# A change to a kernel

A Trainium2 kernel in raw Bass. Each change is traced through the code before it is run; then its result is given, and at the end why.

## The inputs

The reference program's inputs, by name, type and shape:

~~~text
x: float32 [1, 256, 256]
ctx_768: float32 [1, 4096, 192]
mask_1x1xSxS2_bk0: bool [1, 1, 256, 4096]
L0_xattn_ln_gamma: float32 [256]
L0_xattn_ln_beta: float32 [256]
L0_xattn_Wq: float32 [256, 1024]
L0_xattn_Wkv: float32 [192, 2048]
L0_xattn_Wo: float32 [1024, 256]
L0_xattn_bo: float32 [256]
L0_attn_Wqkv_w: float32 [768, 256]
L0_attn_Wqkv_b: float32 [768]
L0_attn_proj: float32 [24, 16]
L0_attn_out_w: float32 [256, 256]
L0_attn_out_b: float32 [256]
L0_ffn_w_q: float32 [2048, 256]
L0_ffn_keys: float32 [8, 64, 2, 128]
L0_ffn_expert_down: float32 [4096, 256]
L0_ffn_expert_up: float32 [4096, 256]
L0_ffn_norm_w: float32 [256]
L1_xattn_Wq: float32 [256, 256]
L1_xattn_bq: float32 [256]
L1_xattn_Wk: float32 [192, 256]
L1_xattn_bk: float32 [256]
L1_xattn_Wv: float32 [192, 256]
L1_xattn_bv: float32 [256]
L1_attn_wq: float32 [256, 256]
L1_attn_bq: float32 [256]
L1_attn_wk: float32 [256, 256]
L1_attn_bk: float32 [256]
L1_attn_wv: float32 [256, 256]
L1_attn_bv: float32 [256]
L1_attn_wo: float32 [256, 256]
L1_attn_bo: float32 [256]
L1_ffn_W_gate_router: float32 [256, 8]
L1_ffn_expert_bias: float32 [8]
L1_ffn_Wg: float32 [8, 256, 192]
L1_ffn_Wu: float32 [8, 256, 192]
L1_ffn_Wd: float32 [8, 192, 256]
L1_ffn_Wg_s: float32 [256, 192]
L1_ffn_Wu_s: float32 [256, 192]
L1_ffn_Wd_s: float32 [192, 256]
~~~

## The kernel

This version passes the check below. Parts that the changes do not touch are left out, as marked.

~~~python
from contextlib import ExitStack
import numpy as np
import concourse.bass as bass
from concourse import mybir
STAGES = 6
ACT = mybir.ActivationFunctionType
ALU = mybir.AluOpType
AX = mybir.AxisListType
F32 = mybir.dt.float32
F32R = mybir.dt.float32r
BF16 = mybir.dt.bfloat16
U32 = mybir.dt.uint32
I32 = mybir.dt.int32
U8 = mybir.dt.uint8
P = 128
T = 256
TT = T // P
D = 256
DC = D // P
# ... lines 20 to 22 left out
NBLK = S2 // BLK
# ... lines 24 to 26 left out
LH, LM = 16, 24
EXPERTS = 4096
ET = EXPERTS // P
EH, NK = 8, 64
GS = 16
# ... lines 32 to 37 stand in the diff
ROWS = ["L0_xattn_bo", "L0_attn_v_b", "L0_attn_out_b", "L1_attn_bv", "L1_attn_bo"]
class Chain:
    def __init__(self, eng, sem):
        self.eng, self.sem, self.n = eng, sem, 0
    def __call__(self, ins):
        self.n += 1
        ins.then_inc(self.sem, 1)
        self.eng.wait_ge(self.sem, self.n)
def build(nc, a, out):
    with ExitStack() as ctx:
        def sb(name, shape, dt=F32):
            return ctx.enter_context(nc.sbuf_tensor(name, shape, dt))
        def at_end(name, shape, back):
            return nc.alloc_sbuf_tensor_at(name, shape, F32R, offset=nc.sbuf_base - 4 * back)
        def sem(name):
            return ctx.enter_context(nc.semaphore(name))
        bank = [ctx.enter_context(nc.psum_tensor(f"bank{i}", [P, 512], F32)) for i in range(8)]
        ident = sb("ident", [P, P])
        turns = sb("turns", [P, XH])
        ones = sb("ones", [P, P])
        x_res = sb("x_res", [P, TT, D])
        xn = sb("xn", [P, TT, D])
# ... lines 60 to 70 left out
            return columns[:, k:k + 1]
        def row(name):
            k = ROWS.index(name) * D
# ... lines 74 to 81 stand in the diff
            return keys_in_u[:, (h - 8) * BLK:(h - 7) * BLK] if h < XH - 1 else keys_in_qT[:, :]
        v_blk = region_a[:, 4096:8192].rearrange("p (t n) -> p t n", t=KT_PER)
        wkv = region_a[:, 8192:12288].rearrange("p (c n) -> p c n", c=2)
        wq = region_a[:, 12288:14336].rearrange("p (c n) -> p c n", c=2)
        o_acc = region_g[:, 0:2048].rearrange("p (t n) -> p t n", t=TT)
        prob = region_g[:, 2048:4096].rearrange("p (b t k) -> p b t k", b=2, t=TT)
        probT = region_g[:, 4096:6144].rearrange("p (b t k) -> p b t k", b=2, t=TT)
        mask_w = region_g[:, 6144:8192]
        oT = region_g[:, 2048:4096].rearrange("p (c n) -> p c n", c=8)
        wo = sb("wo", [P, 8, D])
        qT = sb("qT", [P, 8, T])
        keys_in_qT = at_end("keys_in_qT", [P, BLK], 8 * T)
        qT_flat = qT[:, :, :].rearrange("p m q -> p (m q)")
        region_u = sb("region_u", [P, 8192])
        keys_in_u = at_end("keys_in_u", [P, 7 * BLK], 8192 - 4224)
        region_d = sb("region_d", [P, 8192])
# ... lines 98 to 107 left out
        def part(region, at, size):
            return region[:, at:at + size]
# ... lines 110 to 113 left out
        fq = part(region_a, 4096, 1024).rearrange("p (t h m) -> p t h m", t=TT, h=LH)
        fk = part(region_a, 5120, 1024).rearrange("p (t h m) -> p t h m", t=TT, h=LH)
        fqT = part(region_a, 6144, 1024).rearrange("p (c n) -> p c n", c=4)
        fkT = part(region_a, 7168, 1024).rearrange("p (c n) -> p c n", c=4)
        mixed0 = part(region_a, 8192, 4096).rearrange("p (h i) -> p h i", h=LH)
        mixed1 = part(region_a, 12288, 2048).rearrange("p (h i) -> p h i", h=LH)
        s2 = part(region_g, 0, 1024).rearrange("p (b t k) -> p b t k", b=2, t=TT)
        p2 = part(region_g, 1024, 1024).rearrange("p (b t k) -> p b t k", b=2, t=TT)
        p2T = part(region_g, 2048, 1024).rearrange("p (b k) -> p b k", b=2)
        v2 = part(region_g, 3072, TT * LH * 32).rearrange("p (t h d) -> p t h d", t=TT, h=LH)
        lin = part(region_g, 4672, TT * D).rearrange("p (t h d) -> p t h d", t=TT, h=LH)
# ... lines 125 to 138 stand in the diff
        hidden = region_g[:, :].rearrange("p (h t) -> p h t", h=ET)
        hot_lo = part(region_a, 0, GS * P).bitcast(BF16).rearrange("p (b l s) -> p b l s", b=2, s=GS)
        hot_hi = part(region_a, 2048, 3 * GS * ET).bitcast(BF16).rearrange("p (b w h s) -> p b w h s", b=2, w=3, s=GS)
# ... lines 142 to 147 left out
        top = part(region_a, 5632, TT * 2 * EH * 8).rearrange("p (t g k) -> p t g k", t=TT, g=2 * EH)
        top_i = part(region_a, 5888, TT * 2 * EH * 8).bitcast(U32).rearrange("p (t g k) -> p t g k", t=TT, g=2 * EH)
        top_f = part(region_a, 6144, TT * 2 * EH * 8).rearrange("p (t g k) -> p t g k", t=TT, g=2 * EH)
# ... lines 151 to 184 left out
        w5 = wo[:, :, :].rearrange("p c n -> p (c n)").rearrange("p (w c n) -> p w c n", w=4, c=DC)
        q5T = part(region_g, 0, 512).rearrange("p (c n) -> p c n", c=DC)
        k5T = part(region_g, 512, 512).rearrange("p (c n) -> p c n", c=DC)
        v5 = part(region_g, 1024, 512).rearrange("p (t n) -> p t n", t=TT)
        s5 = part(region_g, 1536, 512).rearrange("p (t n) -> p t n", t=TT)
        p5 = part(region_g, 2048, 512).rearrange("p (t n) -> p t n", t=TT)
        p5T = part(region_g, 2560, 512)
        keep5 = part(region_g, 6016, 512).rearrange("p (t n) -> p t n", t=TT)
        fill5 = part(region_g, 6528, 512).rearrange("p (t n) -> p t n", t=TT)
# ... lines 194 to 206 stand in the diff
        qk_bias = sb("qk_bias", [P, 8])
        q_ls = sb("q_ls", [P, TT, LH])
        k_ls = sb("k_ls", [P, TT, LH])
        k_max = sb("k_max", [P, LH])
        k_stab = sb("k_stab", [P, LH])
        nm2 = sb("nm2", [P, TT, LH])
        sum2 = sb("sum2", [P, TT, LH])
        stat = sb("stat", [P, 4, TT, LH])
        ctx_a = sb("ctx_a", [P, BLK])
        ctx_b = sb("ctx_b", [P, BLK])
        ctx_b_rest = at_end("ctx_b_rest", [P, BLK], BLK)
# ... lines 218 to 232 left out
        x_in, weights_in, mask_in, small_in, wkv_in, wo_in = (
            sem(n) for n in ("x_in", "weights_in", "mask_in", "small_in", "wkv_in", "wo_in"))
        ctx_landed, ctx_free = sem("ctx_landed"), sem("ctx_free")
        dve_step, act_step = sem("dve_step"), sem("act_step")
        consts_set = sem("consts_set")
        blocks_seen, blocks_counted, range_set = sem("blocks_seen"), sem("blocks_counted"), sem("range_set")
        xn_ready, xnT_psum, xnT_ready = sem("xn_ready"), sem("xnT_psum"), sem("xnT_ready")
        q_psum, q_ready = sem("q_psum"), sem("q_ready")
        wkv_upper_set, wkv_split, ctx_split, q_split, q_twice, k_upper_set, k_split, ctx_upper_set = (
            sem(n) for n in ("wkv_upper_set", "wkv_split", "ctx_split", "q_split", "q_twice", "k_upper_set", "k_split",
                             "ctx_upper_set"))
        bias_ready, k_psum, v_psum, v_ready = (
            sem(n) for n in ("bias_ready", "k_psum", "v_psum", "v_ready"))
        s_ready, nm_blk_ready, nm_ready, diff_ready, prob_ready, alpha_ready = (
            sem(n) for n in ("s_ready", "nm_blk_ready", "nm_ready", "diff_ready", "prob_ready", "alpha_ready"))
        pT_psum, pT_ready0, pT_ready1, o_psum, o_added = (
            sem(n) for n in ("pT_psum", "pT_ready0", "pT_ready1", "o_psum", "o_added"))
        l_scaled, run_kept = sem("l_scaled"), sem("run_kept")
        o_normed, oT_psum, oT_ready, y_psum, x_ready = (
            sem(n) for n in ("o_normed", "oT_psum", "oT_ready", "y_psum", "x_ready"))
        var_ready, rstd_ready = sem("var_ready"), sem("rstd_ready")
        stored = sem("stored")
        late_w_in, ctxT_in, ctx_rows_in, masks5_in, moe_in, moe_small_in = (
            sem(n) for n in ("late_w_in", "ctxT_in", "ctx_rows_in", "masks5_in", "moe_in", "moe_small_in"))
        q4_psum, q4_ready, qk4_psum, qk4_ready = (
            sem(n) for n in ("q4_psum", "q4_ready", "qk4_psum", "qk4_ready"))
        s4_psum, nm4_ready, diff4_ready, p4_ready, alpha4_ready, p4T_psum, p4T_ready0, p4T_ready1, o4_psum, o4_added = (
            sem(n) for n in ("s4_psum", "nm4_ready", "diff4_ready", "p4_ready", "alpha4_ready", "p4T_psum",
                             "p4T_ready0", "p4T_ready1", "o4_psum", "o4_added"))
        v5_ready = sem("v5_ready")
        o4_normed, o4T_psum, o4T_ready, ones4_set = (
            sem(n) for n in ("o4_normed", "o4T_psum", "o4T_ready", "ones4_set"))
# ... lines 265 to 270 stand in the diff
        up_in = sem("up_in")
        sim_in, experts_in, wsim_psum, wsim_ready, iota_in = (
            sem(n) for n in ("sim_in", "experts_in", "wsim_psum", "wsim_ready", "iota_in"))
        sim_psum, down_psum, gelu_ready, chosen_ready, chosenT_psum = (
            sem(n) for n in ("sim_psum", "down_psum", "gelu_ready", "chosen_ready", "chosenT_psum"))
        hit_ready, hot_ready, mixw_psum, hidden_ready = (
            sem(n) for n in ("hit_ready", "hot_ready", "mixw_psum", "hidden_ready"))
        lin_in, norm_done = sem("lin_in"), sem("norm_done")
        qk2_psum, q2_ready, k2_ready, v2_psum, v2_ready = (
            sem(n) for n in ("qk2_psum", "q2_ready", "k2_ready", "v2_psum", "v2_ready"))
        fq_psum, fk_psum, k_maxed, k_stab_ready, fq_arg, fk_arg, fq_ready, fk_ready = (
            sem(n) for n in ("fq_psum", "fk_psum", "k_maxed", "k_stab_ready", "fq_arg", "fk_arg", "fq_ready", "fk_ready"))
        k2_diag_zero, k2_diag_in, fq_diag_zero, fq_diag_in, pvT_ready, hvT_ready, turned_psum = (
            sem(n) for n in ("k2_diag_zero", "k2_diag_in", "fq_diag_zero", "fq_diag_in", "pvT_ready", "hvT_ready",
                             "turned_psum"))
        s2_psum, s2_ready, p2_ready, p2T_psum, p2T_ready, pv2_psum = (
            sem(n) for n in ("s2_psum", "s2_ready", "p2_ready", "p2T_psum", "p2T_ready", "pv2_psum"))
        fT_psum, fqT_ready, fkT_ready, mix_psum, mix_ready, hv_psum = (
            sem(n) for n in ("fT_psum", "fqT_ready", "fkT_ready", "mix_psum", "mix_ready", "hv_psum"))
        gap_ready, gap_exp, att_ready, attT_psum, attT_ready = (
            sem(n) for n in ("gap_ready", "gap_exp", "att_ready", "attT_psum", "attT_ready"))
# ... lines 292 to 302 left out
        def layer_norm(dve, step, src, dst, after=None, meanwhile=None):
# ... lines 304 to 309 left out
            nc.vector.tensor_scalar(var[:, :], mv[:, :, 1], EPS_OF_NORM[norms[0]], None, ALU.add).then_inc(var_ready, 1)
# ... lines 311 to 347 left out
        def _(sp):
# ... lines 349 to 351 left out
            sp.dma_start(ident[:, :], a["ident"]).then_inc(small_in, 16)
# ... lines 353 to 361 left out
            first = sp.value_load(rng_i[0:1, 0:1], min_val=0, max_val=NBLK - 1)
# ... lines 363 to 368 left out
            with sp.Fori(0, n_blocks) as i:
                sp.wait_ge(ctx_free, i + 1)
                load_block(within(sp, first + i))
            sp.dma_start(wo[:, :, :], a["Wo"].rearrange("(c p) n -> p c n", p=P)).then_inc(wo_in, 16)
            for dst, name in ((wqk2, "wqk2"), (wv2, "wv2"), (wo2, "wo2")):
                sp.dma_start(dst, a[name].rearrange("(c p) n -> p c n", p=P)).then_inc(lin_in, 16)
            for dst, name in ((proj, "proj"), (minus_half, "minus_half"), (mixT, "mixT"), (qk_bias[:, :], "qk_bias")):
# ... lines 376 to 406 stand in the diff
                sp.dma_start(wq4, a["wq4"].rearrange("(c p) n -> p c n", p=P)).then_inc(late_w_in, 16)
                sp.dma_start(wk4T, a["wk4T"].rearrange("(c p) n -> p c n", p=P)).then_inc(late_w_in, 16)
                sp.dma_start(wv4a, a["wv4"][0:P]).then_inc(late_w_in, 16)
# ... lines 410 to 414 left out
            if STAGES >= 5:
                for w, name in enumerate(("wq5", "wk5", "wv5", "wo5")):
                    sp.dma_start(w5[:, w], a[name].rearrange("(c p) n -> p c n", p=P)).then_inc(late_w_in, 16)
                sp.wait_ge(x_ready, 3)
                sp.dma_start(keep5, a["keep5"].rearrange("p (t n) -> p t n", t=TT)).then_inc(masks5_in, 16)
                sp.dma_start(fill5, a["fill5"].rearrange("p (t n) -> p t n", t=TT)).then_inc(masks5_in, 16)
            if STAGES >= 6:
                sp.dma_start(wr6, a["wr6"].rearrange("(c p) n -> p c n", p=P)).then_inc(moe_small_in, 16)
                sp.dma_start(ebias6, a["ebias6"].partition_broadcast(P)).then_inc(moe_small_in, 16)
                sp.dma_start(iota6, a["iota"][:, 0:MOE]).then_inc(moe_small_in, 16)
                sp.dma_start(owner6, a["owner6"]).then_inc(moe_small_in, 16)
# ... lines 426 to 429 left out
                sp.dma_start(wd6[0:FALL - full * P, full], a["wd6"][full * P:FALL]).then_inc(moe_in, 16)
            sp.wait_ge(x_ready, STAGES)
# ... lines 432 to 434 left out
        def _(pe):
# ... lines 436 to 521 left out
            for c in range(8):
                for t in range(TT):
                    mm = nc.tensor.transpose(bank[c // 2][:, (c % 2) * T + t * P:(c % 2) * T + (t + 1) * P],
                                             o_acc[:, t, c * P:(c + 1) * P], ident[:, :])
# ... lines 526 to 529 left out
            for t in range(TT):
                dst = bank[4][:, t * D:(t + 1) * D]
                nc.tensor.matmul(dst, lhsT=ones[0:1, :], rhs=row("L0_xattn_bo"), start=True, stop=False)
                for c in range(8):
                    mm = nc.tensor.matmul(dst, lhsT=oT[:, c, t * P:(t + 1) * P], rhs=wo[:, c, :],
                                          start=False, stop=c == 7)
# ... lines 536 to 544 stand in the diff
                                          lhsT=wqk2[:, c, m * P:(m + 1) * P], rhs=xnT[:, c, :],
                                          start=c == 0, stop=c == DC - 1)
                if m % 2:
                    mm.then_inc(qk2_psum, 1)
            for t in range(TT):
                dst = bank[6][:, t * D:(t + 1) * D]
                nc.tensor.matmul(dst, lhsT=ones[0:1, :], rhs=row("L0_attn_v_b"), start=True, stop=False)
# ... lines 552 to 555 left out
            for x2, sq, ready, psum, first in ((q2T, q2sq, q2_ready, fq_psum, 0), (k2T, k2sq, k2_ready, fk_psum, 2)):
                pe.wait_ge(ready, 5)
# ... lines 558 to 566 left out
            def scores2(h):
                if h >= 2:
                    pe.wait_ge(s2_ready, h - 1)
# ... lines 570 to 572 left out
                mm.then_inc(s2_psum, 1)
            def turn2(h):
# ... lines 575 to 577 left out
                for j in range(TT):
                    for t in range(TT):
                        mm = nc.tensor.transpose(bank[6 + h % 2][:, (2 * j + t) * P:(2 * j + t + 1) * P],
                                                 p2[:, h % 2, t, j * P:(j + 1) * P], ident[:, :])
                mm.then_inc(p2T_psum, 1)
            def head_rows(banks, h):
                return banks[h // 8][32 * (h % 4):32 * (h % 4) + 32, (h // 4 % 2) * T:(h // 4 % 2 + 1) * T]
            def values2(h):
                pe.wait_ge(p2T_ready, h + 1)
                for j in range(TT):
# ... lines 588 to 593 stand in the diff
                if h < LH:
                    scores2(h)
                if 1 <= h <= LH:
# ... lines 597 to 615 stand in the diff
                    pe.wait_ge(mix_ready, 3 * (c - 1))
                for k in range(2):
                    nc.tensor.matmul(bank[own[k]][:, :], lhsT=fkT[:, c, 0:P],
                                     rhs=fq_diag[:, c, 2 * k:2 * k + 2, :].rearrange("p g n -> p (g n)"),
                                     start=True, stop=True).then_inc(mix_psum, 1)
                nc.tensor.matmul(bank[own[2]][:, :], lhsT=fkT[:, c, P:T], rhs=fq_diag[:, c, :, P:T],
                                 start=True, stop=True).then_inc(mix_psum, 1)
# ... lines 623 to 629 left out
            def turn_back(src, first):
                for t in range(TT):
                    for c in range(4):
                        mm = nc.tensor.transpose(bank[first + t][:, c * P:(c + 1) * P], src[:, c, t * P:(t + 1) * P],
                                                 ident[:, :])
# ... lines 635 to 640 stand in the diff
            products(3)
            mixed_values(2)
            turn_back(pvT, 6)
            mixed_values(3)
            pe.wait_ge(hvT_ready, 2)
            turn_back(hvT, 0)
# ... lines 647 to 663 stand in the diff
                        mm = nc.tensor.matmul(bank[2 + 2 * t + half][:, :], lhsT=xnT[:, c, t * P:(t + 1) * P],
                                              rhs=w_sim[:, c, half * 512:(half + 1) * 512],
                                              start=c == 0, stop=c == DC - 1)
                    mm.then_inc(sim_psum, 1)
            pe.wait_ge(experts_in, 32)
            for e in range(ET):
# ... lines 670 to 672 left out
                for c in range(DC):
                    mm = nc.tensor.matmul(bank[(6, 7, 0, 1)[b % 4]][:, (e % 2) * T:(e % 2 + 1) * T],
                                          lhsT=downT[:, c, e * P:(e + 1) * P], rhs=xnT[:, c, :],
# ... lines 676 to 817 left out
            pe.wait_ge(moe_small_in, 64)
# ... lines 819 to 826 left out
            def gate_and_up(m):
# ... lines 828 to 836 left out
                        mm.then_inc(psum, 1)
                if m == 0:
                    pe.wait_ge(w6_ready, 1)
# ... lines 840 to 847 stand in the diff
                n = rows_of(m)
                pe.wait_ge(h6_ready, m + 1)
                for t in range(TT):
                    mm = nc.tensor.matmul(bank[(7, 0)[t]][:, 0:D], lhsT=h6[0:n, m, t * P:(t + 1) * P],
                                          rhs=wd6[0:n, m, :], start=m == 0, stop=m == FT - 1)
                if m == FT - 1:
                    mm.then_inc(y_psum, 1)
            for m in range(FT + 1):
                if m < FT:
# ... lines 857 to 860 left out
        def _(act):
# ... lines 862 to 867 left out
            for j in range(4):
                two = slice(2 * j, 2 * j + 2)
                act.wait_ge(q_psum, j + 1)
                nc.scalar.activation(qT[:, two, :], bank[2 + j][:, :].rearrange("p (m q) -> p m q", m=2),
                                     ACT.Copy, scale=XD ** -0.5).then_inc(q_ready, 1)
# ... lines 873 to 875 left out
                for s in range(2):
                    own, other = slice(64 * s, 64 * s + 64), slice(64 * (1 - s), 64 * (1 - s) + 64)
                    nc.scalar.copy(q_upper[other, two, s, :], qT[own, two, :]).then_inc(q_twice, 1)
            act.wait_ge(range_set, 1)
            n_blocks = act.value_load(rng_i[0:1, 1:2], min_val=1, max_val=NBLK)
            with act.Fori(0, n_blocks) as i:
                base = act.snap(i * XH)
                base8 = act.snap(i * 8)
                for j in range(8):
# ... lines 885 to 888 left out
                    nc.scalar.copy(keys_of(2 * j + 1)[64:128], bank[2 * (j % 2)][64:128, :]).then_inc(k_upper_set, 1)
# ... lines 890 to 902 left out
                def copy_pT(h):
# ... lines 904 to 906 left out
                    nc.scalar.copy(probT[:, h % 2, 1, :], bank[5][:, :]).then_inc(pT_ready1, 1)
# ... lines 908 to 912 left out
            for j in range(0, 4, 2):
                act.wait_ge(oT_psum, j + 1)
                nc.scalar.copy(oT[:, 2 * j:2 * j + 2, :],
                               bank[j][:, :].rearrange("p (m q) -> p m q", m=2)).then_inc(oT_ready, 1)
# ... lines 917 to 922 stand in the diff
                act.wait_ge(qk2_psum, 3 + m // 2)
                ins = nc.scalar.activation(k2T[:, m, :], bank[4 + m // 2][:, (m % 2) * T:(m % 2 + 1) * T], ACT.Identity,
# ... lines 925 to 934 stand in the diff
                    act.wait_ge(p2T_psum, h - 1)
                for t in range(TT):
                    nc.scalar.activation(p2[:, h % 2, t, :], s2[:, h % 2, t, :], ACT.Exp, scale=-1.0,
                                         bias=nm2[:, t, h:h + 1], accum_out=sum2[:, t, h:h + 1]).then_inc(p2_ready, 1)
            def copy_p2T(h):
# ... lines 940 to 942 left out
                nc.scalar.copy(p2T[:, h % 2, :], bank[6 + h % 2][:, :]).then_inc(p2T_ready, 1)
            def two_chunks(b):
                return bank[b][:, :].rearrange("p (c n) -> p c n", c=2)
            for h in range(LH + 1):
                if h < LH:
# ... lines 948 to 962 stand in the diff
                act.wait_ge(hv_psum, 2 * k + 2)
                nc.scalar.copy(hvT[:, 2 * k:2 * k + 2, :], two_chunks((3, 5)[k])).then_inc(hvT_ready, 1)
            act.wait_ge(attT_psum, 1)
            nc.scalar.copy(attT[:, 0, :], bank[0][:, 0:T]).then_inc(attT_ready, 1)
            if STAGES < 3:
# ... lines 968 to 977 stand in the diff
            for b in range(ET // 2):
                act.wait_ge(down_psum, b + 1)
# ... lines 980 to 982 left out
            if STAGES < 4:
# ... lines 984 to 986 left out
            nc.scalar.copy(xnT[:, 0, :], bank[0][:, 0:T]).then_inc(xnT_ready, 1)
            act.wait_ge(qk4_psum, 1)
            nc.scalar.copy(qk_a, bank[3][:, 0:T]).then_inc(qk4_ready, 1)
# ... lines 990 to 1000 left out
            def copy_p4T(u):
# ... lines 1002 to 1004 left out
                nc.scalar.copy(p4T[:, u % 2, 0:512], bank[4][:, :]).then_inc(p4T_ready0, 1)
# ... lines 1006 to 1011 left out
            nc.scalar.copy(o4T_a, bank[0][:, 0:T]).then_inc(o4T_ready, 1)
# ... lines 1013 to 1016 left out
            nc.scalar.copy(xnT[:, 0, :], bank[0][:, 0:T]).then_inc(xnT_ready, 1)
            act.wait_ge(qkv5_psum, 2)
            for m in range(DC):
                nc.scalar.activation(k5T[:, m, :], bank[4][:, m * T:(m + 1) * T], ACT.Identity,
                                     bias=column("L1_attn_bk", m)).then_inc(qkv5_ready, 1)
# ... lines 1022 to 1026 left out
            nc.scalar.copy(attT[:, 0, :], bank[2][:, 0:T]).then_inc(attT_ready, 1)
# ... lines 1028 to 1031 left out
            nc.scalar.copy(xnT[:, 0, :], bank[0][:, 0:T]).then_inc(xnT_ready, 1)
# ... lines 1033 to 1042 left out
        def _(dve):
            step = Chain(dve, dve_step)
            nc.vector.memset(ones[:, :], 1.0).then_inc(consts_set, 1)
# ... lines 1046 to 1078 left out
            nc.vector.tensor_scalar(xnT[:, 1, :], bank[7][:, 0:T], column("L0_xattn_ln_gamma", 1), column("L0_xattn_ln_beta", 1),
                                    ALU.mult, ALU.add).then_inc(xnT_ready, 1)
            dve.wait_ge(wkv_upper_set, 1)
            nc.vector.tensor_copy(wkv_parts[0:64], wkv[0:64, 1, :]).then_inc(wkv_split, 1)
            nc.vector.tensor_tensor(wkv_parts[64:128], wkv[64:128, 1, :], wkv_upper.bitcast(F32),
                                    ALU.subtract).then_inc(wkv_split, 1)
# ... lines 1085 to 1092 left out
            first = dve.value_load(rng_i[0:1, 0:1], min_val=0, max_val=NBLK - 1)
            n_blocks = dve.value_load(rng_i[0:1, 1:2], min_val=1, max_val=NBLK)
            mask_b = mask_w.bitcast(U8).rearrange("p (t k) -> p t k", t=TT)
            with dve.Fori(0, n_blocks) as i:
# ... lines 1097 to 1104 left out
                nc.vector.tensor_scalar(bias_h[:, :, :], mask_b[:, :, bass.ds(at, BLK)], -1.0, -MASKED,
                                        ALU.add, ALU.mult).then_inc(bias_ready, 1)
# ... lines 1107 to 1113 left out
                def maxima(h):
# ... lines 1115 to 1125 left out
                    nc.vector.tensor_tensor(m_diff[:, h, :], nm_new[:, h, :], nm_run[:, h, :],
                                            ALU.subtract).then_inc(diff_ready, 1)
# ... lines 1128 to 1148 left out
                nc.vector.tensor_tensor(l_run[:, :, :], l_run[:, :, :], alpha[:, :, :], ALU.mult).then_inc(l_scaled, 1)
# ... lines 1150 to 1168 left out
            nc.vector.tensor_tensor(x_res[:, :, :], x_res[:, :, :],
                                    bank[4][:, :].rearrange("p (t d) -> p t d", t=TT), ALU.add).then_inc(x_ready, 1)
            dve.wait_ge(x_ready, 1)
# ... lines 1172 to 1181 left out
            for m in range(4):
                dve.wait_ge(qk2_psum, 1 + m // 2)
                nc.vector.tensor_scalar(q2T[:, m, :], bank[2 + m // 2][:, (m % 2) * T:(m % 2 + 1) * T], 0.5,
                                        qk_bias[:, m:m + 1], ALU.mult, ALU.add).then_inc(q2_ready, 1)
            dve.wait_ge(q2_ready, 4)
            nc.vector.tensor_tensor(q2sq, q2T, q2T, ALU.mult).then_inc(q2_ready, 1)
# ... lines 1188 to 1192 left out
            for t in range(TT):
                dve.wait_ge(fq_psum, t + 1)
                step(nc.vector.tensor_reduce(q_ls[:, t, :], features(t), AX.X, ALU.max))
                nc.vector.tensor_tensor(fq[:, t, :, 0:LM], features(t),
                                        q_ls[:, t, :].unsqueeze(2).to_broadcast([P, LH, LM]), ALU.subtract
                                        ).then_inc(fq_arg, 1)
            for t in range(TT):
                dve.wait_ge(fk_psum, t + 1)
# ... lines 1201 to 1204 left out
            for t in range(TT):
                nc.vector.tensor_tensor(fk[:, t, :, 0:LM], features(2 + t),
                                        k_stab[:, :].unsqueeze(2).to_broadcast([P, LH, LM]), ALU.subtract
                                        ).then_inc(fk_arg, 1)
            for h in range(LH):
                dve.wait_ge(s2_psum, h + 1)
                if h >= 2:
                    dve.wait_ge(p2_ready, 2 * h - 2)
                for t in range(TT):
                    ins = nc.vector.tensor_tensor_reduce(s2[:, h % 2, t, :], bank[4 + h % 2][:, t * T:(t + 1) * T],
# ... lines 1215 to 1224 stand in the diff
            ins.then_inc(gap_ready, 1)
            for c in range(4):
                own = (6, 7, 2) if c % 2 == 0 else (0, 1, 4)
                for k in range(2):
                    dve.wait_ge(mix_psum, 3 * c + k + 1)
                    nc.vector.tensor_tensor(mixed0[:, 4 * c + 2 * k:4 * c + 2 * k + 2, :],
                                            bank[own[k]][:, :].rearrange("p (h i) -> p h i", h=2),
                                            mixT[:, 0:T].unsqueeze(1).to_broadcast([P, 2, T]), ALU.mult
                                            ).then_inc(mix_ready, 1)
                dve.wait_ge(mix_psum, 3 * c + 3)
# ... lines 1235 to 1239 left out
            dve.wait_ge(p2_ready, 2 * LH)
# ... lines 1241 to 1264 left out
            nc.vector.tensor_tensor(x_res[:, :, :], x_res[:, :, :],
                                    bank[2][:, :].rearrange("p (t d) -> p t d", t=TT), ALU.add).then_inc(x_ready, 1)
            dve.wait_ge(x_ready, 2)
# ... lines 1268 to 1279 left out
            for t in range(TT):
                nc.vector.tensor_scalar(xn[:, t], xn[:, t], rstd[:, t:t + 1], None, ALU.mult).then_inc(xn_ready, 1)
# ... lines 1282 to 1370 left out
            nc.vector.tensor_tensor(x_res[:, :, :], x_res[:, :, :],
                                    bank[6][:, :].rearrange("p (t d) -> p t d", t=TT), ALU.add).then_inc(x_ready, 1)
            dve.wait_ge(x_ready, 3)
# ... lines 1374 to 1385 left out
            for m in range(DC):
                nc.vector.tensor_scalar(q4T[:, m, :], bank[2][:, m * T:(m + 1) * T], column("L1_xattn_bq", m), None,
                                        ALU.add).then_inc(q4_ready, 1)
# ... lines 1389 to 1409 left out
            def add_values4(u):
# ... lines 1411 to 1413 left out
                nc.vector.scalar_tensor_tensor(o4[:, t, :], o4[:, t, :], alpha4[:, u:u + 1], bank[6 + u % 2][:, 0:CD],
                                               ALU.mult, ALU.add).then_inc(o4_added, 1)
# ... lines 1416 to 1432 left out
            for t in range(TT):
                nc.vector.tensor_scalar(o4[:, t, :], o4[:, t, :], l4[:, t:t + 1], None, ALU.mult).then_inc(o4_normed, 1)
# ... lines 1435 to 1437 left out
            nc.vector.tensor_tensor(x_res[:, :, :], x_res[:, :, :],
                                    bank[2][:, :].rearrange("p (t d) -> p t d", t=TT), ALU.add).then_inc(x_ready, 1)
            dve.wait_ge(x_ready, 4)
# ... lines 1441 to 1446 left out
            for m in range(DC):
                nc.vector.tensor_scalar(q5T[:, m, :], bank[3][:, m * T:(m + 1) * T], column("L1_attn_bq", m),
                                        D ** -0.5, ALU.add, ALU.mult).then_inc(qkv5_ready, 1)
# ... lines 1450 to 1461 left out
            for t in range(TT):
                ins = nc.vector.tensor_scalar(att_flat[:, t], bank[1][:, t * D:(t + 1) * D], l4[:, t:t + 1], None, ALU.mult)
# ... lines 1464 to 1467 left out
            nc.vector.tensor_tensor(x_res[:, :, :], x_res[:, :, :],
                                    bank[4][:, :].rearrange("p (t d) -> p t d", t=TT), ALU.add).then_inc(x_ready, 1)
            dve.wait_ge(x_ready, 5)
            if STAGES < 6:
# ... lines 1472 to 1477 stand in the diff
            dve.wait_ge(router_exp, 1)
            score, biased, best2, chosen1, weight = (r6[:, k, :, 0:MOE] for k in (0, 1, 2, 3, 5))
            step(nc.vector.tensor_scalar(score, score, 1.0, None, ALU.add))
            step(nc.vector.reciprocal(score, score))
            step(nc.vector.tensor_tensor(biased, score, ebias6.unsqueeze(1).to_broadcast([P, TT, MOE]), ALU.add))
# ... lines 1483 to 1492 left out
            for t in range(TT):
                ins = nc.vector.scalar_tensor_tensor(chosen1[:, t], iota6, best2[:, t, 1:2], chosen1[:, t],
                                                     ALU.is_equal, ALU.add)
            step(ins)
            step(nc.vector.tensor_tensor(chosen1, chosen1, score, ALU.mult))
            step(nc.vector.tensor_reduce(r6_s[:, :], chosen1, AX.X, ALU.add))
            step(nc.vector.tensor_scalar(r6_s[:, :], r6_s[:, :], 1e-20, None, ALU.add))
            step(nc.vector.reciprocal(r6_s[:, :], r6_s[:, :]))
            for t in range(TT):
# ... lines 1502 to 1508 stand in the diff
                dve.wait_ge(silu_ready, m + 1)
                step(nc.vector.tensor_tensor(h6[0:n, m, :], bank[5 + m % 2][0:n, 0:T], silu6[0:n, m % 2, :], ALU.mult))
                nc.vector.tensor_tensor(h6[0:n, m, :], bank[5 + m % 2][0:n, T:2 * T], h6[0:n, m, :], ALU.mult
                                        ).then_inc(h6_ready, 1)
            dve.wait_ge(y_psum, 6)
            for t in range(TT):
                ins = nc.vector.tensor_tensor(x_res[:, t], x_res[:, t], bank[(7, 0)[t]][:, 0:D], ALU.add)
            ins.then_inc(x_ready, 1)
        @block.gpsimd
        def _(pool):
            pool.wait_ge(q_split, 8)
            for s in range(2):
                own, other = slice(64 * s, 64 * s + 64), slice(64 * (1 - s), 64 * (1 - s) + 64)
                for half in (own, other):
                    nc.gpsimd.tensor_tensor(q_rest[half, :, s, :], qT[own, :, :], q_upper[own, :, s, :].bitcast(F32),
                                            ALU.subtract).then_inc(q_twice, 1)
            if STAGES < 2:
# ... lines 1526 to 1539 stand in the diff
    f = {k: np.asarray(v) for k, v in i.items()}
    f["L0_attn_v_b"] = f["L0_attn_Wqkv_b"][2 * D:]
    wqk = np.zeros((D, 2 * LH, 32), np.float32)
    wqk[:, :, :16] = f["L0_attn_Wqkv_w"][:2 * D].T.reshape(D, 2 * LH, 16)
    bqk = np.zeros((2 * LH, 32), np.float32)
    bqk[:, :16] = f["L0_attn_Wqkv_b"][:2 * D].reshape(2 * LH, 16)
    proj, minus_half = np.zeros((4, 32, 4, 32), np.float32), np.zeros((4, 32, 4, 32), np.float32)
# ... lines 1547 to 1549 left out
    query, key = np.arange(T)[:, None], np.arange(T)[None, :]
    window = (key <= query) & (key >= query - 128)
    mixT = ((key <= query) - 0.25 * window).T.astype(np.float32)
    a = {
# ... lines 1554 to 1559 left out
        "wqk2": wqk.reshape(D, -1), "wv2": np.ascontiguousarray(f["L0_attn_Wqkv_w"][2 * D:].T),
        "wo2": np.ascontiguousarray(f["L0_attn_out_w"].T), "qk_bias": np.ascontiguousarray(bqk.reshape(8, P).T),
        "proj": proj.reshape(P, P),
        "w_q": f["L0_ffn_w_q"], "keysT": np.ascontiguousarray(f["L0_ffn_keys"].transpose(3, 0, 2, 1).reshape(P, -1)),
        "downT": np.ascontiguousarray(f["L0_ffn_expert_down"].T), "up": f["L0_ffn_expert_up"],
        "ctx": f["ctx_768"][0], "wq4": f["L1_xattn_Wq"],
        "wk4T": np.concatenate([f["L1_xattn_Wk"].T, f["L1_xattn_bk"][:, None]], axis=1),
        "wv4": np.concatenate([f["L1_xattn_Wv"], f["L1_xattn_bv"][None]], axis=0),
        "wq5": f["L1_attn_wq"], "wk5": f["L1_attn_wk"], "wv5": f["L1_attn_wv"], "wo5": f["L1_attn_wo"],
        "wr6": f["L1_ffn_W_gate_router"], "ebias6": f["L1_ffn_expert_bias"],
        "wg6": np.concatenate([f["L1_ffn_Wg"].transpose(1, 0, 2).reshape(D, -1), f["L1_ffn_Wg_s"]], axis=1),
# ... lines 1571 to 1577 stand in the diff
        "mixT": np.concatenate([mixT[:P], mixT[P:, P:]], axis=1),
        "ident": np.eye(P, dtype=np.float32),
        "block_numbers": np.stack([np.arange(NBLK) - NBLK, np.arange(NBLK) + 1]).astype(np.float32),
# ... lines 1581 to 1594 left out
~~~

## The check

Each version is built for the chip and then run in the instruction-level simulator with its race detector on. The run must end, and the outputs must be finite and agree with the reference within bounds. A version can fail by a data race, a semaphore race, a deadlock, NaN or inf, wrong values, a read of memory that it has not written, or a refusal by the build. The simulator fills memory that was never written with NaN and refuses most reads of bytes that still belong to an earlier tile.

## Change 1, to the kernel above

~~~diff
--- before.py
+++ after.py
@@ -32,6 +32,7 @@
 FF, MOE = 192, 8
 FALL = (MOE + 1) * FF
 FT = (FALL + P - 1) // P
+OWNERS = 32 + MOE + 1
 UNITS = 2 * S2 // 1024
 COLUMNS = ["L0_xattn_ln_gamma", "L0_xattn_ln_beta", "L0_ffn_norm_w", "L1_xattn_bq", "L1_attn_bq", "L1_attn_bk"]
 EPS_OF_NORM = [1e-5] * 4 + [1e-6] + [1e-5] * 3
@@ -74,8 +75,10 @@
             return rows[0:1, k:k + D]
         region_a = sb("region_a", [P, 14336])
         keys_in_a = at_end("keys_in_a", [P, 8 * BLK], 14336)
+        owner6_r = at_end("owner6_r", [P, FALL], 14336 - FT * D)
         wkv_parts = at_end("wkv_parts", [P, 2048], 14336 - 8192 - 2048)
         region_g = sb("region_g", [P, 8192])
+        w6T = at_end("w6T", [P, T], 8192 - 512 - FT * T)
         def keys_of(h):
             if h < 8:
                 return keys_in_a[:, h * BLK:(h + 1) * BLK]
@@ -125,14 +128,13 @@
         pvT = part(region_g, 5184, 1024).rearrange("p (c n) -> p c n", c=4)
         hvT = part(region_g, 6208, 1024).rearrange("p (c n) -> p c n", c=4)
         k2_diag = part(region_a, 8192, 4096).rearrange("p (c g n) -> p c g n", c=4, g=4)
-        fq_diag = part(region_a, 0, 4096).rearrange("p (c g n) -> p c g n", c=4, g=4)
+        fq_diag = part(region_d, 0, 4096).rearrange("p (c g n) -> p c g n", c=4, g=4)
         att = part(region_g, 4160, TT * D).rearrange("p (t h d) -> p t h d", t=TT, h=LH)
         att_flat = part(region_g, 4160, TT * D).rearrange("p (t n) -> p t n", t=TT)
         attT = sb("attT", [P, DC, T])
         ctx_b_upper = at_end("ctx_b_upper", [P, BLK], DC * T)
-        w_q_half = [t.rearrange("p (g d) -> p g d", g=EH) for t in (
-            qT_flat, wo[:, :, :].rearrange("p c n -> p (c n)"))]
-        keysT = part(region_u, 4224, 1024)
+        w_q3 = part(region_d, 0, 4096).rearrange("p (g d) -> p g d", g=2 * EH)
+        keysT = part(region_d, 4096, 1024)
         downT = region_d[:, :].rearrange("p (c e) -> p c e", c=DC)
         up = region_u[:, :].rearrange("p (h d) -> p h d", h=ET)
         w_sim = sb("w_sim", [P, DC, 2 * EH * NK])
@@ -194,13 +196,12 @@
         wg6 = part(region_u, 0, DC * FALL).rearrange("p (c n) -> p c n", c=DC)
         wu6 = part(region_u, DC * FALL, DC * FALL).rearrange("p (c n) -> p c n", c=DC)
         wd6 = part(region_a, 0, FT * D).rearrange("p (m n) -> p m n", m=FT)
-        owner6 = part(region_a, FT * D, FALL)[0:MOE + 1]
+        owner6 = part(region_a, FT * D, FALL)[0:OWNERS]
         wr6 = part(region_a, FT * D + FALL, DC * MOE).rearrange("p (c n) -> p c n", c=DC)
         ebias6 = part(region_a, FT * D + FALL + 16, MOE)
         iota6 = part(region_a, FT * D + FALL + 24, MOE)
         silu6 = part(region_g, 0, 2 * T).rearrange("p (b n) -> p b n", b=2)
         h6 = part(region_g, 512, FT * T).rearrange("p (m n) -> p m n", m=FT)
-        w6T = part(region_g, 512 + FT * T, T)[0:MOE + 1]
         r6 = sb("r6", [P, 6, TT, MOE + 1])
         r6_i = sb("r6_i", [P, TT, 8], U32)
         r6_s = sb("r6_s", [P, TT])
@@ -265,6 +266,7 @@
         qkv5_psum, qkv5_ready, s5_psum, s5_ready, p5_ready, p5T_psum, p5T_ready, o5_psum = (
             sem(n) for n in ("qkv5_psum", "qkv5_ready", "s5_psum", "s5_ready", "p5_ready", "p5T_psum", "p5T_ready",
                              "o5_psum"))
+        owner6_ready = sem("owner6_ready")
         router_psum, router_exp, w6_ready, w6T_psum, w6T_ready, gate_psum, up6_psum, silu_ready, h6_ready = (
             sem(n) for n in ("router_psum", "router_exp", "w6_ready", "w6T_psum", "w6T_ready", "gate_psum", "up6_psum",
                              "silu_ready", "h6_ready"))
@@ -376,31 +378,28 @@
                 sp.dma_start(dst, a[name]).then_inc(lin_in, 16)
             sp.dma_start(band, a["band"].rearrange("p (t k) -> p t k", t=TT)).then_inc(lin_in, 16)
             if STAGES >= 3:
-                w_q = a["w_q"].rearrange("(g p) d -> p g d", p=P)
                 sp.wait_ge(o_normed, 1)
+                sp.dma_start(w_q3, a["w_q"].rearrange("(g p) d -> p g d", p=P)).then_inc(sim_in, 16)
                 sp.dma_start(keysT, a["keysT"]).then_inc(sim_in, 16)
-                sp.dma_start(w_q_half[0], w_q[:, 0:EH]).then_inc(sim_in, 16)
-                sp.wait_ge(x_ready, 1)
-                sp.dma_start(w_q_half[1], w_q[:, EH:2 * EH]).then_inc(sim_in, 16)
-                for c in range(DC):
-                    sp.dma_start(downT[:, c], a["downT"][c * P:(c + 1) * P]).then_inc(experts_in, 16)
             if STAGES >= 2:
                 sp.wait_ge(k2_diag_zero, 1)
                 sp.wait_ge(k2_ready, 4)
                 for g in range(4):
                     own = slice(32 * g, 32 * g + 32)
                     sp.dma_start(k2_diag[own, :, g, :], k2T[own, :, :]).then_inc(k2_diag_in, 16)
-                sp.wait_ge(fq_diag_zero, 2)
+                sp.wait_ge(fq_diag_zero, 1)
                 sp.wait_ge(fqT_ready, 2)
                 for g in range(4):
                     own = slice(32 * g, 32 * g + LM)
                     sp.dma_start(fq_diag[own, :, g, :], fqT[own, :, :]).then_inc(fq_diag_in, 16)
             if STAGES >= 3:
+                sp.wait_ge(mix_psum, 12)
+                for c in range(DC):
+                    sp.dma_start(downT[:, c], a["downT"][c * P:(c + 1) * P]).then_inc(experts_in, 16)
+            if STAGES >= 3:
                 sp.wait_ge(x_ready, 2)
                 sp.dma_start(iota, a["iota"]).then_inc(iota_in, 16)
                 for c in range(2):
-                    if c == 1:
-                        sp.wait_ge(wsim_psum, 4)
                     sp.dma_start(up[:, c * 16:(c + 1) * 16], a["up"].rearrange("(h l) d -> l h d", l=P)[:, c * 16:(c + 1) * 16]
                                  ).then_inc(up_in, 16)
             if STAGES >= 4:
@@ -536,9 +535,18 @@
             mm.then_inc(y_psum, 1)
             if STAGES < 2:
                 return
+            pe.wait_ge(sim_in, 32)
+            for c in range(DC):
+                for g in range(2 * EH):
+                    mm = nc.tensor.matmul(bank[(3, 5, 6, 7)[2 * c + g // EH]][:, (g % EH) * NK:(g % EH + 1) * NK],
+                                          lhsT=w_q3[:, g, c * P:(c + 1) * P], rhs=keysT[:, g * NK:(g + 1) * NK],
+                                          start=True, stop=True)
+                    if g % EH == EH - 1:
+                        mm.then_inc(wsim_psum, 1)
             turn_xn(pe, 2, (bank[0], bank[1]))
             pe.wait_ge(lin_in, 128)
             pe.wait_ge(xnT_ready, 4)
+            pe.wait_ge(wsim_ready, 4)
             for m in range(8):
                 for c in range(DC):
                     mm = nc.tensor.matmul(bank[2 + m // 2][:, (m % 2) * T:(m % 2 + 1) * T],
@@ -588,6 +596,15 @@
                     mm = nc.tensor.matmul(head_rows((bank[2], bank[3]), h), lhsT=v2[:, j, h, :],
                                           rhs=p2T[:, h % 2, j * T:(j + 1) * T], start=j == 0, stop=j == TT - 1)
                 mm.then_inc(pv2_psum, 1)
+            def turn_features(f):
+                for c in range(4):
+                    for t in range(TT):
+                        mm = nc.tensor.transpose(bank[c // 2][:, (c % 2) * T + t * P:(c % 2) * T + (t + 1) * P],
+                                                 f[:, t, 4 * c:4 * c + 4, :].rearrange("p h m -> p (h m)"), ident[:, :])
+                    if c % 2:
+                        mm.then_inc(fT_psum, 1)
+            pe.wait_ge(fq_ready, 2)
+            turn_features(fq)
             pe.wait_ge(v2_ready, 1)
             pe.wait_ge(k2_diag_in, 64)
             for h in range(LH + 2):
@@ -597,19 +614,15 @@
                     turn2(h - 1)
                 if h == 2:
                     pe.wait_ge(fk_arg, 2)
+                if h == 3:
+                    pe.wait_ge(fk_ready, 2)
+                    pe.wait_ge(fqT_ready, 2)
+                    turn_features(fk)
                 if h >= 2:
                     values2(h - 2)
-            for f, ready, banks in ((fq, fq_ready, (0, 1)), (fk, fk_ready, (4, 5))):
-                pe.wait_ge(ready, 2)
-                for c in range(4):
-                    for t in range(TT):
-                        mm = nc.tensor.transpose(bank[banks[c // 2]][:, (c % 2) * T + t * P:(c % 2) * T + (t + 1) * P],
-                                                 f[:, t, 4 * c:4 * c + 4, :].rearrange("p h m -> p (h m)"), ident[:, :])
-                    if c % 2:
-                        mm.then_inc(fT_psum, 1)
             pe.wait_ge(fq_diag_in, 64)
             pe.wait_ge(fkT_ready, 2)
-            pe.wait_ge(pvT_ready, 2)
+            pe.wait_ge(pvT_ready, 1)
             def products(c):
                 own = (6, 7, 2) if c % 2 == 0 else (0, 1, 4)
                 if c >= 2:
@@ -635,6 +648,7 @@
                 mm.then_inc(turned_psum, 1)
             products(0)
             products(1)
+            pe.wait_ge(pvT_ready, 2)
             mixed_values(0)
             products(2)
             mixed_values(1)
@@ -647,17 +661,8 @@
             turn_and_project(pe, 1, att_flat, (bank[0], bank[1]), wo2, row("L0_attn_out_b"), bank[2])
             if STAGES < 3:
                 return
-            pe.wait_ge(sim_in, 48)
-            for c in range(DC):
-                for g in range(2 * EH):
-                    mm = nc.tensor.matmul(bank[3 + 2 * c + g // EH][:, (g % EH) * NK:(g % EH + 1) * NK],
-                                          lhsT=w_q_half[g // EH][:, g % EH, c * P:(c + 1) * P],
-                                          rhs=keysT[:, g * NK:(g + 1) * NK], start=True, stop=True)
-                    if g % EH == EH - 1:
-                        mm.then_inc(wsim_psum, 1)
             turn_xn(pe, 3, (bank[0], bank[1]))
             pe.wait_ge(xnT_ready, 6)
-            pe.wait_ge(wsim_ready, 4)
             for t in range(TT):
                 for half in range(2):
                     for c in range(DC):
@@ -840,8 +845,10 @@
                     for t in range(TT):
                         mm = nc.tensor.transpose(bank[2][0:MOE + 1, t * P:(t + 1) * P], r6[:, 5, t, :], ident[:, :])
                     mm.then_inc(w6T_psum, 1)
-                    pe.wait_ge(w6T_ready, 1)
-                mm = nc.tensor.matmul(bank[5 + m % 2][0:n, T:2 * T], lhsT=owner6[:, m * P:m * P + n], rhs=w6T,
+                    pe.wait_ge(w6T_ready, 2)
+                    pe.wait_ge(owner6_ready, 1)
+                mm = nc.tensor.matmul(bank[5 + m % 2][0:n, T:2 * T], lhsT=owner6_r[0:OWNERS, m * P:m * P + n],
+                                      rhs=w6T[0:OWNERS, :],
                                       start=True, stop=True)
                 mm.then_inc(up6_psum, 1)
             def down(m):
@@ -917,6 +924,10 @@
             if STAGES < 2:
                 return
             rstd_by_exp(act, 3)
+            for k in range(4):
+                act.wait_ge(wsim_psum, k + 1)
+                nc.scalar.copy(w_sim[:, k // 2, (k % 2) * 512:(k % 2 + 1) * 512], bank[(3, 5, 6, 7)[k]][:, :]
+                               ).then_inc(wsim_ready, 1)
             act.wait_ge(xnT_psum, 2)
             nc.scalar.copy(xnT[:, 0, :], bank[0][:, 0:T]).then_inc(xnT_ready, 1)
             for m in range(4):
@@ -925,10 +936,18 @@
                                            bias=qk_bias[:, 4 + m:5 + m], scale=0.5).then_inc(k2_ready, 1)
             act.wait_ge(k2_ready, 4)
             nc.scalar.activation(k2sq, k2T, ACT.Square).then_inc(k2_ready, 1)
-            for arg, ready, f in ((fq_arg, fq_ready, fq), (fk_arg, fk_ready, fk)):
+            def exp_features(arg, ready, f):
                 for t in range(TT):
                     act.wait_ge(arg, t + 1)
                     nc.scalar.activation(f[:, t, :, 0:LM], f[:, t, :, 0:LM], ACT.Exp).then_inc(ready, 1)
+            def copy_features(first, fT, ready):
+                for k in range(2):
+                    act.wait_ge(fT_psum, first + k)
+                    nc.scalar.activation(fT[:, 2 * k:2 * k + 2, :], bank[k][:, :].rearrange("p (c n) -> p c n", c=2),
+                                         ACT.Copy, bias=1e-4).then_inc(ready, 1)
+            exp_features(fq_arg, fq_ready, fq)
+            copy_features(1, fqT, fqT_ready)
+            exp_features(fk_arg, fk_ready, fk)
             def exps2(h):
                 act.wait_ge(s2_ready, h + 1)
                 if h >= 2:
@@ -948,15 +967,13 @@
                     exps2(h)
                 if h >= 1:
                     copy_p2T(h - 1)
+                if h == 4:
+                    copy_features(3, fkT, fkT_ready)
                 if h == LH // 2 + 2:
                     act.wait_ge(pv2_psum, LH // 2)
                     nc.scalar.copy(pvT[:, 0:2, :], two_chunks(2)).then_inc(pvT_ready, 1)
             act.wait_ge(pv2_psum, LH)
             nc.scalar.copy(pvT[:, 2:4, :], two_chunks(3)).then_inc(pvT_ready, 1)
-            for k in range(2):
-                act.wait_ge(fT_psum, 3 + k)
-                nc.scalar.activation(fkT[:, 2 * k:2 * k + 2, :], two_chunks(4 + k), ACT.Copy, bias=1e-4
-                                     ).then_inc(fkT_ready, 1)
             act.wait_ge(gap_ready, 1)
             nc.scalar.activation(stat[:, 1], stat[:, 0], ACT.Exp, scale=-1.0).then_inc(gap_exp, 1)
             for k in range(2):
@@ -968,10 +985,6 @@
                 return
             rstd_by_exp(act, 4)
             rstd_by_exp(act, 5)
-            for k in range(4):
-                act.wait_ge(wsim_psum, k + 1)
-                nc.scalar.copy(w_sim[:, k // 2, (k % 2) * 512:(k % 2 + 1) * 512], bank[3 + k][:, :]
-                               ).then_inc(wsim_ready, 1)
             act.wait_ge(xnT_psum, 3)
             nc.scalar.activation(xnT[:, 0, :], bank[0][:, 0:T], ACT.Copy, scale=column("L0_ffn_norm_w", 0)
                                  ).then_inc(xnT_ready, 1)
@@ -1215,10 +1228,7 @@
                                                          band[:, t, :], -1.0, 3e38, ALU.add, ALU.min,
                                                          accum_out=nm2[:, t, h:h + 1])
                 ins.then_inc(s2_ready, 1)
-            for k in range(2):
-                dve.wait_ge(fT_psum, 1 + k)
-                nc.vector.tensor_scalar(fqT[:, 2 * k:2 * k + 2, :], bank[k][:, :].rearrange("p (c n) -> p c n", c=2),
-                                        1e-4, None, ALU.add).then_inc(fqT_ready, 1)
+            dve.wait_ge(s2_ready, LH)
             step(nc.vector.tensor_tensor(stat[:, 0], nm2[:, :, :], q_ls[:, :, :], ALU.add))
             for t in range(TT):
                 ins = nc.vector.tensor_tensor(stat[:, 0, t], stat[:, 0, t], k_stab[:, :], ALU.add)
@@ -1472,6 +1482,7 @@
                 return
             layer_norm(dve, step, x_res, xn, after=xn_ready)
             nc.vector.memset(r6[:, 5, :, MOE:MOE + 1], 1.0)
+            step(nc.vector.tensor_scalar(w6T[0:OWNERS, :], xn[0:OWNERS, 0, :], 0.0, None, ALU.mult))
             dve.wait_ge(moe_small_in, 64)
             dve.wait_ge(xnT_psum, 6)
             nc.vector.tensor_copy(xnT[:, 1, :], bank[1][:, 0:T]).then_inc(xnT_ready, 1)
@@ -1502,7 +1513,10 @@
                 ins = nc.vector.tensor_scalar(weight[:, t], chosen1[:, t], r6_s[:, t:t + 1], None, ALU.mult)
             ins.then_inc(w6_ready, 1)
             dve.wait_ge(w6T_psum, 1)
-            nc.vector.tensor_copy(w6T, bank[2][0:MOE + 1, 0:T]).then_inc(w6T_ready, 1)
+            nc.vector.tensor_copy(w6T[0:MOE + 1, :], bank[2][0:MOE + 1, 0:T]).then_inc(w6T_ready, 1)
+            dve.wait_ge(w6T_ready, 1)
+            nc.vector.tensor_tensor(w6T[32:OWNERS, :], bank[2][0:MOE + 1, 0:T], w6T[0:MOE + 1, :].bitcast(F32),
+                                    ALU.subtract).then_inc(w6T_ready, 1)
             for m in range(FT):
                 n = min(P, FALL - m * P)
                 dve.wait_ge(up6_psum, m + 1)
@@ -1526,14 +1540,16 @@
                 return
             pool.wait_ge(x_ready, 1)
             nc.gpsimd.memset(part(region_a, 8192, 4096), 0.0).then_inc(k2_diag_zero, 1)
+            if STAGES >= 3:
+                pool.wait_ge(wsim_psum, 4)
+            nc.gpsimd.memset(part(region_d, 0, 4096), 0.0).then_inc(fq_diag_zero, 1)
             pool.wait_ge(k_maxed, 1)
             nc.gpsimd.partition_all_reduce(k_stab[:, :], k_max[:, :], P, bass.bass_isa.ReduceOp.max
                                            ).then_inc(k_stab_ready, 1)
-            pool.wait_ge(fk_psum, 2)
-            nc.gpsimd.memset(part(region_a, 2048, 2048), 0.0).then_inc(fq_diag_zero, 1)
-            pool.wait_ge(s2_psum, LH)
-            pool.wait_ge(k2_diag_in, 64)
-            nc.gpsimd.memset(part(region_a, 0, 2048), 0.0).then_inc(fq_diag_zero, 1)
+            if STAGES < 6:
+                return
+            pool.wait_ge(moe_small_in, 64)
+            nc.gpsimd.tensor_copy(owner6_r[0:OWNERS, :], owner6).then_inc(owner6_ready, 1)
 def by_tile(m):
     return m.astype(np.float32).reshape(TT, P, T).transpose(1, 0, 2).reshape(P, -1)
 def laid_out(i):
@@ -1571,7 +1587,8 @@
         "wu6": np.concatenate([f["L1_ffn_Wu"].transpose(1, 0, 2).reshape(D, -1), f["L1_ffn_Wu_s"]], axis=1),
         "wd6": np.concatenate([f["L1_ffn_Wd"].reshape(-1, D), f["L1_ffn_Wd_s"]], axis=0),
         "keep5": by_tile(key > query + 1), "fill5": by_tile(np.where(key > query + 1, 0, -1e9)),
-        "owner6": (np.arange(FALL)[None] // FF == np.arange(MOE + 1)[:, None]).astype(np.float32),
+        "owner6": np.where(np.arange(OWNERS)[:, None] < 32, np.arange(FALL)[None] // FF == np.arange(OWNERS)[:, None],
+                           np.arange(FALL)[None] // FF == np.arange(OWNERS)[:, None] - 32).astype(np.float32),
         "iota": np.tile(np.arange(P, dtype=np.float32), (P, 1)),
         "minus_half": minus_half.reshape(P, P),
         "band": by_tile(np.where(window, 0, -10000.0)),
~~~

### Trace

1. Hunks in order.
 - OWNERS = 32+8+1 = 41.
 - New F32R views: owner6_r over region_a, w6T over region_g.
 - fq_diag moves from region_a to region_d 0..4096. w_q3 takes region_d 0..4096, keysT region_d 4096..5120.
 - owner6 grows to 41 rows. New semaphore owner6_ready.
 - SP: w_q3 and keysT after o_normed 1; downT after mix_psum 12; fq_diag_zero threshold 1; the second half of up loses its wsim_psum wait.
 - PE: wsim products move to stage 2, in banks 3, 5, 6, 7. Feature turns both use banks 0, 1. pvT_ready is waited at 1, then 2. The owner matmul has K=41.
 - ACT: wsim copies move earlier; copy_features takes over fqT.
 - DVE: fqT copies removed, s2_ready wait added; w6T zero fill and residual added.
 - Pool: memset of region_d, copy of owner6.
 - Host: owner6 has 41 rows.

2. Aliases. FALL = 9·192 = 1728, FT = 14, FT·D = 3584. owner6_r starts 14336−3584 floats behind the base, hence at region_a 3584..5312, exactly owner6. It is created beside keys_in_a, before region_g moves the base. w6T is 8192−512−3584 = 4096 back, so region_g 4096..4352, directly after h6 (512..4096). Both land on the intended bytes.

3. Can w_q3 or keysT hit live data in region_d? `sp.wait_ge(o_normed, 1)` replaces x_ready 1 for the first use of region_d. Printed work between those points reads o_acc, ident, oT, wo, ones, rows, x_res and PSUM banks, none in region_d. Lines 98 to 107 hide other tenants, so nothing can be asserted about them. The stage 2 weights are not there: the old downT filled all of region_d from x_ready 1 while they were still needed. sim_in receives 2·16 = 32, and PE waits 32.

4. Early wsim banks. Index 2c+g//8 runs 0..3, giving banks 3, 5, 6, 7. Bank 3 last held turned oT, whose copies precede the wo matmuls reading oT. Bank 5 last held pT, copied by ACT before PE used probT. The output banks were consumed by DVE before o_normed. y is in bank 4 and untouched. ACT copies k=0..3 from the same bank tuple into w_sim, raising wsim_ready to 4; PE waits 4 before qk2 writes banks 2..5 and v2 writes bank 6. Each start=True clears only written bits in its bank, and the Trainium skill's PSUM page says the data stays; no group accumulates across these writes. Layout order is unchanged.

5. Could this order deadlock? ACT does rstd_by_exp, then wsim copies, then xnT. PE issues wsim first and then turns xn, which needs rstd from ACT. No cycle appears. Pool waits wsim_psum 4 before all-reduce; wsim needs only SP's loads and PE's earlier work.

6. region_d's next tenants. PE reads w_q3, wsim_psum reaches 4, Pool zeroes 0..4096, fq_diag_zero becomes 1, SP copies four fqT strips, fq_diag_in reaches 64, and PE forms the products. Each chunk increments mix_psum three times, so four chunks give 12, and `sp.wait_ge(mix_psum, 12)` precedes downT. keysT was finished earlier on PE. That chain closes it. SP issues the strips before this wait, so products are not held by it.

7. Feature turns. The loop's `first` values 0 and 2, and the fk_arg wait before values2 in banks 2 and 3, fit q features in banks 0, 1 and k features in 2, 3; the body is hidden. PE waits fq_ready 2, which follows DVE's subtracts through fq_arg, then writes banks 0, 1. fT_psum becomes 1, 2, and ACT raises fqT_ready to 2. At h=3 PE waits fk_ready 2 and fqT_ready 2 and reuses the banks: fT_psum 3, 4.
 ACT at h=4 runs exps2(4), copy_p2T(3), then copy_features(3). PE reaches scores2(4) and turn2(3) after the h=3 turn, needing only s2_ready 3, and p2_ready and p2T_ready from earlier ACT work. At h=0 and h=15 no new wait applies. The loop advances.

8. Products. Chunk 0 uses 6, 7, 2. Bank 2 is released by pvT_ready 1, after pv2_psum 8; banks 6 and 7 by p2T_ready 16, waited in values2(15). Chunk 1 uses 0, 1, 4: fkT_ready 2 covers 0 and 1; bank 4's last DVE read, s2_ready 15, lies behind p2_ready and p2T_ready. mixed_values(0) comes after pvT_ready 2, which releases bank 3. The early start is covered.

9. DVE's gap lost the fT_psum waits; does nm2 remain ordered? `dve.wait_ge(s2_ready, LH)` waits for DVE's own last score reduction. SBUF operands q_ls and k_stab had earlier waits. The unconditional second half of up writes region_u 4096..8192; keysT is gone from there, and x_ready 2 follows PE's stage 2 reads.

10. Owner operands. moe_small_in reaches 64 before Pool rounds owner6 into owner6_r, same bytes elementwise, in SBUF only. PE waits owner6_ready 1. Rows 9..31 are zero because FALL//FF ends at 8; rows 32..40 repeat rows 0..8. m=13 has n=64. Both operands are F32R with K=41.

11. w6T contents. Zero fill covers 41 partitions and T=D=256 columns; then rows 0..8 take the rounded weights (w6T_ready 1), and rows 32..40 take bank 2 minus rows 0..8 (w6T_ready 2). The subtraction has one PSUM and one SBUF input, both starting at partition 0, output at quadrant start 32: legal. `dve.wait_ge(w6T_ready, 1)` orders the read-back, and PE waits 2. No unwritten row enters K.

12. Is the earlier write to region_g 4096..4352 safe? att_flat covers 4160..4672 and was read by PE in stage 5; attT then feeds y, and DVE added y before x_ready 5. Hence those reads are done.

13. Is xn complete at `step(nc.vector.tensor_scalar(w6T[0:OWNERS, :], xn[0:OWNERS, 0, :], ...))`? layer_norm writes xn on DVE and signals xn_ready; a memset of r6 follows, then this read. The Trainium skill's VectorE page says its drain does not make a same-engine read-after-write safe, although one intervening instruction removed the measured staleness. The memset is such an instruction, and xn's t=1 write may be another. Whether layer_norm ends with its own wait stands in omitted lines. xn·0 is zero for any finite value, stale or fresh, so values are unaffected; only the race detector could object.

14. Weighing. Every visible bank, region and count closes. The riskiest new access is fq_diag sharing region_d with w_q3 and downT, closed by `pool.wait_ge(wsim_psum, 4)` and `sp.wait_ge(mix_psum, 12)`. The remaining doubt is the xn read in step 13, which would be a data race if layer_norm does not wait. The forecast is a pass, with that race as the alternative.

Verdict before the run: it passes the check (chance of passing: 62 in 100).

### Result

The version failed with a data race.

~~~text
RaceCondition: Single-core race (core 0)
READ(xn) without proper synchronization with prior op WRITE(xn) which is DVE instruction #894, but this READ is only synchronized with DVE instructions through #893.
Prior Instruction I-4063 : DVE TensorScalarPtr wait:S[dve_step]>=143 out=[dt.float32@xn_set:[[512, 128], [1, 256]]] in=[dt.float32@x_res_set:[[512, 128], [1, 256]], dt.float32@mv_set:[[4, 128], [1, 1]], dt.float32@rstd_set:[[2, 128], [1, 1]]] op0=AluOpType.subtract reverse0=False op1=AluOpType.mult reverse1=False apply_transpose=False is_tensor_scalar_addr=False is_scalar_tensor_tensor=False is_tensor_tensor_scan=False negate_second_output=False  update:S[xn_ready]++1
Current Instruction I-4066 : DVE TensorScalarPtr out=[dt.float32r@w6T_52_set:[[256, 41], [1, 256]]] in=[dt.float32@xn_set:[[512, 41], [1, 256]], 0] op0=AluOpType.mult reverse0=False op1=AluOpType.bypass reverse1=False apply_transpose=False is_tensor_scalar_addr=False is_scalar_tensor_tensor=False is_tensor_tensor_scan=False negate_second_output=False  update:S[dve_step]++1
~~~

## Trying a fix

Step 13 found this fault: I-4066, the `w6T` fill, reads `xn` from DVE #894 while synchronized only through #893. The memset supplies no wait. A repair needs a finite, ordered source; `x_res` is covered by `dve.wait_ge(x_ready, 5)` and needs no unprinted `xn_ready` count.

~~~diff
--- before.py
+++ after.py
@@ -1483,5 +1483,5 @@
             layer_norm(dve, step, x_res, xn, after=xn_ready)
             nc.vector.memset(r6[:, 5, :, MOE:MOE + 1], 1.0)
-            step(nc.vector.tensor_scalar(w6T[0:OWNERS, :], xn[0:OWNERS, 0, :], 0.0, None, ALU.mult))
+            step(nc.vector.tensor_scalar(w6T[0:OWNERS, :], x_res[0:OWNERS, 0, :], 0.0, None, ALU.mult))
             dve.wait_ge(moe_small_in, 64)
             dve.wait_ge(xnT_psum, 6)
~~~

The fill no longer touches `xn`, and the last write of `x_res` before it is already waited for through `x_ready` 5. Shape, dtype and the zero result stay the same, and `step` orders the fill before the weight copies and the final update of `x_res`. No count changes. The remaining risk is a later fault in the owner matmul or the reuse of region_g that this race hid; a pass is much more likely. Chance of passing: 88 in 100.

The patched version passed the check.

The run confirms that moving the fill off `xn` clears the race, and that no later fault in the owner matmul or region_g stops the check; the patched version was not run on a chip. This cures the fault and gives up none of the change. Leaving the fill on `xn` and moving it below `dve.wait_ge(xnT_psum, 6)` would likely also serve, if the left-out `turn_xn` waits for `xn_ready`; no run tried that.

## Why change 1 failed

The rule is in the message: even on one engine, a read needs a wait or an explicit drain that covers the earlier write. A `Chain` call waits on its own semaphore, which covers the instruction handed to it and the DVE instructions before that one. The write of `xn` raises another semaphore, and no `step` call stands between it and the fill; the `step` around the fill waits only after the fill. Before the change the printed stage 6 lines had no DVE read of `xn` at this place, so DVE needed no such wait here.

On a chip (not run) the values would not suffer. The operand is multiplied by 0.0, so any finite xn, old or new, gives zero, and the Trainium skill's VectorE page says that one intervening DVE op, here the `r6` memset, removes the measured staleness. Only the checker objects.

The trace in hindsight. Step 13 quoted the faulty line and named the right race, then left it open, and step 14 forecast a pass. Step 14 also called the `fq_diag` sharing of region_d the riskiest new access, when the read of `xn` was. Step 13 gave weight to the intervening memset and to the product with zero. Those bear on the chip's values; they provide no wait, and the check fails a version for unordered accesses whatever the values.

The printed code leaned to a race. `after=xn_ready` names a semaphore outside the chain, and the printed norm of the third stage has the form `.then_inc(xn_ready, 1)` on the `xn` write, with no `step` around it. Between the norm and the new line stands just the memset, with no `dve.wait_ge(xn_ready, ...)`. A wait hidden inside `layer_norm` was the less likely reading.

Steps 6 and 11, on region_d and on the contents of `w6T`, hold; the patched version, which keeps the other changes, passed the check.

To carry over. When a new DVE instruction reads a buffer that DVE has just written, find a wait or an explicit drain that covers the write: a wait on the semaphore that it or a later DVE compute instruction increments, or on one that another engine raises after it has waited for the write; neither program order, an intervening compute instruction nor a multiply by zero satisfies the race detector.
